# Roll layer, GpSimd stream: output-bias add split into column slices and interleaved with the gather issue, with a longer lag and a filler memset

A Trainium2 kernel in raw Bass, reviewed for correctness before it was run.

## The reference

~~~python
import numpy as np
import jax
import jax.numpy as jnp
def _softmax(x, axis=-1):
    return jax.nn.softmax(x, axis=axis)
def _gelu(x):
    return jax.nn.gelu(x, approximate=True)
def _silu(x):
    return jax.nn.silu(x)
def _sigmoid(x):
    return jax.nn.sigmoid(x)
def _layernorm(x, axis=-1, eps=1e-05):
    m = jnp.mean(x, axis=axis, keepdims=True)
    v = jnp.var(x, axis=axis, keepdims=True)
    return (x - m) / jnp.sqrt(v + eps)
def _scatter_add(tgt, idx, src, axis=0):
    return tgt.at[idx].add(src)
def _segment_sum(src, seg, n):
    return jax.ops.segment_sum(src, seg, n)
kernel_name = 'mk_early_fusion_d2_tok_img1024_r4_8a9f63'
def setup_inputs(seed: int=0):
    np.random.seed(seed)
    _w = jnp.asarray
    def _rec_inputs():
        import jax
        import jax.numpy as jnp
        _rk = jax.random.key(seed)
        x = -0.00016672 + 0.999947 * jax.random.normal(jax.random.fold_in(_rk, 1), (32, 3, 96, 96), jnp.float32)
        txt = -0.000196989 + 0.577976 * jax.random.normal(jax.random.fold_in(_rk, 2), (32, 32, 256), jnp.float32)
        return (x, txt)
    x, txt = _rec_inputs()
    def _L0_tok_setup():
        import jax, jax.numpy as jnp
        import numpy as np
        PATCH = 16
        D_MODEL = 256
        def patchify(imgs, p):
            n, c, H, W = imgs.shape
            h, w = (H // p, W // p)
            x = imgs.reshape(n, c, h, p, w, p)
            x = jnp.einsum('nchpwq->nhwpqc', x)
            return x.reshape(n, h * w, p * p * c)
        key = jax.random.key(seed)
        k1, k2, k3 = jax.random.split(key, 3)
        val = jax.random.normal(k1, (64, 3, 96, 96), dtype=jnp.float32)
        in_dim = PATCH * PATCH * 3
        bound = 1.0 / np.sqrt(in_dim)
        W = jax.random.uniform(k2, (D_MODEL, in_dim), dtype=jnp.float32, minval=-bound, maxval=bound)
        b = jax.random.uniform(k3, (D_MODEL,), dtype=jnp.float32, minval=-bound, maxval=bound)
        return {'val': val, 'W': W, 'b': b}
    _L0_tok_all = _L0_tok_setup()
    _L0_tok_in = {k: v for k, v in _L0_tok_all.items() if k in ('W', 'b')}
    del _L0_tok_all
    def _L0_attn_setup():
        import jax, jax.numpy as jnp
        import numpy as np
        D_MODEL = 256
        N_HEADS = 16
        WINDOW = 64
        SEQ = 1024
        BATCH = 1
        NEG_INF = -1e+30
        key = jax.random.key(seed)
        ks = jax.random.split(key, 5)
        scale = 0.02
        inp = {'x': jax.random.normal(ks[0], (BATCH, SEQ, D_MODEL), jnp.float32)}
        for i, name in enumerate(['Wq', 'Wk', 'Wv', 'Wo']):
            inp[name] = jax.random.normal(ks[1 + i], (D_MODEL, D_MODEL), jnp.float32) * scale
        for name in ['bq', 'bk', 'bv', 'bo']:
            inp[name] = jnp.zeros((D_MODEL,), jnp.float32)
        return inp
    _L0_attn_all = _L0_attn_setup()
    _L0_attn_in = {k: v for k, v in _L0_attn_all.items() if k in ('Wq', 'bq', 'Wk', 'bk', 'Wv', 'bv', 'Wo', 'bo')}
    del _L0_attn_all
    def _L0_ffn_setup():
        import jax, jax.numpy as jnp
        import numpy as np
        H = 256
        I = 128
        E = 64
        G = 8
        TOPK_GROUP = 4
        K = 8
        I_SH = 256
        SCALE = 2.5
        def _route(x, router_w, e_bias):
            T = x.shape[0]
            scores = jax.nn.sigmoid(x.astype(jnp.float32) @ router_w.T.astype(jnp.float32))
            sfc = jax.lax.stop_gradient(scores) + e_bias[None, :]
            group_scores = jax.lax.top_k(sfc.reshape(T, G, E // G), 2)[0].sum(-1)
            _, gidx = jax.lax.top_k(group_scores, TOPK_GROUP)
            gmask = jax.nn.one_hot(gidx, G, dtype=sfc.dtype).sum(1)
            smask = jnp.repeat(gmask, E // G, axis=1)
            masked = jnp.where(smask > 0, sfc, 0.0)
            _, topk_idx = jax.lax.top_k(masked, K)
            w = jnp.take_along_axis(scores, topk_idx, axis=1)
            w = w / (w.sum(-1, keepdims=True) + 1e-20)
            return (topk_idx, w * SCALE)
        key = jax.random.key(seed)
        ks = jax.random.split(key, 9)
        s = 0.02
        return {'hidden_states': jax.random.normal(ks[0], (2, 256, H), jnp.float32), 'router_w': jax.random.normal(ks[1], (E, H), jnp.float32) * s, 'e_bias': jnp.zeros((E,), jnp.float32), 'Wg': jax.random.normal(ks[2], (E, H, I), jnp.float32) * s, 'Wu': jax.random.normal(ks[3], (E, H, I), jnp.float32) * s, 'Wd': jax.random.normal(ks[4], (E, I, H), jnp.float32) * s, 'SWg': jax.random.normal(ks[5], (H, I_SH), jnp.float32) * s, 'SWu': jax.random.normal(ks[6], (H, I_SH), jnp.float32) * s, 'SWd': jax.random.normal(ks[7], (I_SH, H), jnp.float32) * s}
    _L0_ffn_all = _L0_ffn_setup()
    _L0_ffn_in = {k: v for k, v in _L0_ffn_all.items() if k in ('router_w', 'e_bias', 'Wg', 'Wu', 'Wd', 'SWg', 'SWu', 'SWd')}
    del _L0_ffn_all
    def _L1_attn_setup():
        import jax, jax.numpy as jnp
        import numpy as np
        EMBED_DIM = 256
        NUM_HEADS = 16
        HEAD_DIM = EMBED_DIM // NUM_HEADS
        SCALING = HEAD_DIM ** (-0.5)
        key = jax.random.key(seed)
        k1, k2, k3, k4, k5 = jax.random.split(key, 5)
        B, S, E, H = (2, 512, EMBED_DIM, NUM_HEADS)
        x = jax.random.normal(k1, (B, S, E), dtype=jnp.float32)
        W_A = jax.random.normal(k2, (H, E), dtype=jnp.float32) * E ** (-0.5)
        W_V = jax.random.normal(k3, (E, E), dtype=jnp.float32) * E ** (-0.5)
        W_O = jax.random.normal(k4, (E, E), dtype=jnp.float32) * E ** (-0.5)
        b_O = jax.random.normal(k5, (E,), dtype=jnp.float32) * 0.01
        return {'x': x, 'W_A': W_A, 'W_V': W_V, 'W_O': W_O, 'b_O': b_O}
    _L1_attn_all = _L1_attn_setup()
    _L1_attn_in = {k: v for k, v in _L1_attn_all.items() if k in ('W_A', 'W_V', 'W_O', 'b_O')}
    del _L1_attn_all
    def _L1_ffn_setup():
        import jax, jax.numpy as jnp
        import numpy as np
        B, S, D, F, E = (4, 512, 256, 1024, 8)
        key = jax.random.key(seed)
        ks = jax.random.split(key, 7)
        s1 = 1.0 / np.sqrt(D)
        s2 = 1.0 / np.sqrt(F)
        x = jax.random.normal(ks[0], (B, S, D), dtype=jnp.float32)
        W1 = jax.random.uniform(ks[1], (E, D, F), jnp.float32, -s1, s1)
        b1 = jax.random.uniform(ks[2], (E, F), jnp.float32, -s1, s1)
        W2 = jax.random.uniform(ks[3], (E, F, D), jnp.float32, -s2, s2)
        b2 = jax.random.uniform(ks[4], (E, D), jnp.float32, -s2, s2)
        Wr = jax.random.uniform(ks[5], (D, E), jnp.float32, -s1, s1)
        br = jax.random.uniform(ks[6], (E,), jnp.float32, -s1, s1)
        return {'x': x, 'W1': W1, 'b1': b1, 'W2': W2, 'b2': b2, 'Wr': Wr, 'br': br}
    _L1_ffn_all = _L1_ffn_setup()
    _L1_ffn_in = {k: v for k, v in _L1_ffn_all.items() if k in ('W1', 'b1', 'W2', 'b2', 'Wr', 'br')}
    del _L1_ffn_all
    return {'x': x, 'txt': txt, 'L0_tok_W': _L0_tok_in['W'], 'L0_tok_b': _L0_tok_in['b'], 'L0_attn_Wq': _L0_attn_in['Wq'], 'L0_attn_bq': _L0_attn_in['bq'], 'L0_attn_Wk': _L0_attn_in['Wk'], 'L0_attn_bk': _L0_attn_in['bk'], 'L0_attn_Wv': _L0_attn_in['Wv'], 'L0_attn_bv': _L0_attn_in['bv'], 'L0_attn_Wo': _L0_attn_in['Wo'], 'L0_attn_bo': _L0_attn_in['bo'], 'L0_ffn_router_w': _L0_ffn_in['router_w'], 'L0_ffn_e_bias': _L0_ffn_in['e_bias'], 'L0_ffn_Wg': _L0_ffn_in['Wg'], 'L0_ffn_Wu': _L0_ffn_in['Wu'], 'L0_ffn_Wd': _L0_ffn_in['Wd'], 'L0_ffn_SWg': _L0_ffn_in['SWg'], 'L0_ffn_SWu': _L0_ffn_in['SWu'], 'L0_ffn_SWd': _L0_ffn_in['SWd'], 'L1_attn_W_A': _L1_attn_in['W_A'], 'L1_attn_W_V': _L1_attn_in['W_V'], 'L1_attn_W_O': _L1_attn_in['W_O'], 'L1_attn_b_O': _L1_attn_in['b_O'], 'L1_ffn_W1': _L1_ffn_in['W1'], 'L1_ffn_b1': _L1_ffn_in['b1'], 'L1_ffn_W2': _L1_ffn_in['W2'], 'L1_ffn_b2': _L1_ffn_in['b2'], 'L1_ffn_Wr': _L1_ffn_in['Wr'], 'L1_ffn_br': _L1_ffn_in['br']}
def reference(x, txt, L0_tok_W, L0_tok_b, L0_attn_Wq, L0_attn_bq, L0_attn_Wk, L0_attn_bk, L0_attn_Wv, L0_attn_bv, L0_attn_Wo, L0_attn_bo, L0_ffn_router_w, L0_ffn_e_bias, L0_ffn_Wg, L0_ffn_Wu, L0_ffn_Wd, L0_ffn_SWg, L0_ffn_SWu, L0_ffn_SWd, L1_attn_W_A, L1_attn_W_V, L1_attn_W_O, L1_attn_b_O, L1_ffn_W1, L1_ffn_b1, L1_ffn_W2, L1_ffn_b2, L1_ffn_Wr, L1_ffn_br):
    import jax
    import jax.numpy as jnp
    def _L0_tok_ref(val, W, b):
        import jax, jax.numpy as jnp
        import numpy as np
        PATCH = 16
        D_MODEL = 256
        def patchify(imgs, p):
            n, c, H, W = imgs.shape
            h, w = (H // p, W // p)
            x = imgs.reshape(n, c, h, p, w, p)
            x = jnp.einsum('nchpwq->nhwpqc', x)
            return x.reshape(n, h * w, p * p * c)
        patches = patchify(val, PATCH)
        return jnp.einsum('nld,md->nlm', patches, W) + b
    def _L0_attn_ref(x, Wq, bq, Wk, bk, Wv, bv, Wo, bo):
        import jax, jax.numpy as jnp
        import numpy as np
        D_MODEL = 256
        N_HEADS = 16
        WINDOW = 64
        SEQ = 1024
        BATCH = 1
        NEG_INF = -1e+30
        B, S, D = x.shape
        H = N_HEADS
        hd = D // H
        q = (x @ Wq + bq).reshape(B, S, H, hd).transpose(0, 2, 1, 3)
        k = (x @ Wk + bk).reshape(B, S, H, hd).transpose(0, 2, 1, 3)
        v = (x @ Wv + bv).reshape(B, S, H, hd).transpose(0, 2, 1, 3)
        scale = 1.0 / jnp.sqrt(jnp.asarray(hd, x.dtype))
        scores = jnp.einsum('bhqd,bhkd->bhqk', q, k) * scale
        i = jnp.arange(S)[:, None]
        j = jnp.arange(S)[None, :]
        allowed = (j <= i) & (i - j < WINDOW)
        scores = jnp.where(allowed, scores, NEG_INF)
        attn = jax.nn.softmax(scores, axis=-1)
        out = jnp.einsum('bhqk,bhkd->bhqd', attn, v)
        out = out.transpose(0, 2, 1, 3).reshape(B, S, D)
        return out @ Wo + bo
    def _L0_ffn_ref(hidden_states, router_w, e_bias, Wg, Wu, Wd, SWg, SWu, SWd):
        import jax, jax.numpy as jnp
        import numpy as np
        H = 256
        I = 128
        E = 64
        G = 8
        TOPK_GROUP = 4
        K = 8
        I_SH = 256
        SCALE = 2.5
        def _route(x, router_w, e_bias):
            T = x.shape[0]
            scores = jax.nn.sigmoid(x.astype(jnp.float32) @ router_w.T.astype(jnp.float32))
            sfc = jax.lax.stop_gradient(scores) + e_bias[None, :]
            group_scores = jax.lax.top_k(sfc.reshape(T, G, E // G), 2)[0].sum(-1)
            _, gidx = jax.lax.top_k(group_scores, TOPK_GROUP)
            gmask = jax.nn.one_hot(gidx, G, dtype=sfc.dtype).sum(1)
            smask = jnp.repeat(gmask, E // G, axis=1)
            masked = jnp.where(smask > 0, sfc, 0.0)
            _, topk_idx = jax.lax.top_k(masked, K)
            w = jnp.take_along_axis(scores, topk_idx, axis=1)
            w = w / (w.sum(-1, keepdims=True) + 1e-20)
            return (topk_idx, w * SCALE)
        orig_shape = hidden_states.shape
        x = hidden_states.reshape(-1, orig_shape[-1])
        T = x.shape[0]
        topk_idx, topk_w = _route(x, router_w, e_bias)
        coef = jnp.zeros((T, E), topk_w.dtype).at[jnp.arange(T)[:, None], topk_idx].add(topk_w)
        g = jnp.einsum('th,ehi->tei', x, Wg)
        u = jnp.einsum('th,ehi->tei', x, Wu)
        h = jax.nn.silu(g) * u * coef[:, :, None]
        moe_out = jnp.einsum('tei,eih->th', h, Wd)
        shared = jax.nn.silu(x @ SWg) * (x @ SWu) @ SWd
        return (moe_out + shared).reshape(orig_shape)
    def _L1_attn_ref(x, W_A, W_V, W_O, b_O):
        import jax, jax.numpy as jnp
        import numpy as np
        EMBED_DIM = 256
        NUM_HEADS = 16
        HEAD_DIM = EMBED_DIM // NUM_HEADS
        SCALING = HEAD_DIM ** (-0.5)
        B, S, E = x.shape
        H, D = (NUM_HEADS, HEAD_DIM)
        z = jnp.einsum('bse,he->bsh', x, W_A) * SCALING
        z = jax.nn.softmax(z, axis=1)
        zp = jnp.transpose(z, (0, 2, 1))
        i = jnp.arange(S)[:, None]
        j = jnp.arange(S)[None, :]
        idx = (i - j) % S
        tril = (j <= i).astype(x.dtype)
        roll = zp[:, :, idx] * tril
        v = jnp.einsum('bse,fe->bsf', x, W_V).reshape(B, S, H, D)
        out = jnp.einsum('bhij,bjhd->bihd', roll, v).reshape(B, S, E)
        return jnp.einsum('bse,fe->bsf', out, W_O) + b_O
    def _L1_ffn_ref(x, W1, b1, W2, b2, Wr, br):
        import jax, jax.numpy as jnp
        import numpy as np
        B, S, D, F, E = (4, 512, 256, 1024, 8)
        b, s, d = x.shape
        e = Wr.shape[1]
        logits = x @ Wr + br
        idx = jnp.argmax(logits, axis=-1)
        probs = jax.nn.softmax(logits, axis=-1)
        gates = jnp.take_along_axis(probs, idx[..., None], axis=-1)[..., 0]
        xf = x.reshape(-1, d)
        idxf = idx.reshape(-1)
        gf = gates.reshape(-1)
        out = jnp.zeros_like(xf)
        for ei in range(e):
            h = jax.nn.gelu(xf @ W1[ei] + b1[ei], approximate=False)
            y = h @ W2[ei] + b2[ei]
            mask = (idxf == ei).astype(xf.dtype)
            out = out + y * (gf * mask)[:, None]
        return out.reshape(b, s, d)
    h = _L0_tok_ref(x, L0_tok_W, L0_tok_b)
    h = jnp.concatenate([h, txt], axis=1)
    h = h + _L0_attn_ref(_layernorm(h, axis=-1), L0_attn_Wq, L0_attn_bq, L0_attn_Wk, L0_attn_bk, L0_attn_Wv, L0_attn_bv, L0_attn_Wo, L0_attn_bo)
    h = h + _L0_ffn_ref(_layernorm(h, axis=-1), L0_ffn_router_w, L0_ffn_e_bias, L0_ffn_Wg, L0_ffn_Wu, L0_ffn_Wd, L0_ffn_SWg, L0_ffn_SWu, L0_ffn_SWd)
    h = h + _L1_attn_ref(_layernorm(h, axis=-1), L1_attn_W_A, L1_attn_W_V, L1_attn_W_O, L1_attn_b_O)
    h = h + _L1_ffn_ref(_layernorm(h, axis=-1), L1_ffn_W1, L1_ffn_b1, L1_ffn_W2, L1_ffn_b2, L1_ffn_Wr, L1_ffn_br)
    return h
_drawn_inputs = setup_inputs
def setup_inputs(seed=0):
    import zlib
    import numpy as np
    out = dict(_drawn_inputs(seed))
    spreads = {'L0_attn_bq': (0.0, 0.8),
     'L0_attn_bk': (0.0, 0.8),
     'L0_attn_bv': (0.0, 0.1),
     'L0_attn_bo': (0.0, 0.1),
     'L0_ffn_e_bias': (0.0, 0.391)}
    factors = {'L0_attn_Wq': 8.0,
     'L0_attn_Wk': 8.0,
     'L0_ffn_router_w': 3.403,
     'L0_ffn_Wg': 2.839,
     'L0_ffn_Wu': 2.828,
     'L0_ffn_Wd': 2.782,
     'L1_attn_b_O': 3.092,
     'L1_ffn_b1': 8.0,
     'L1_ffn_b2': 7.421,
     'L1_ffn_br': 2.724}
    for name, (base, spread) in spreads.items():
        noise = np.random.default_rng([zlib.crc32(name.encode()), seed]).standard_normal(out[name].shape)
        drawn = base * np.exp(spread * noise) if base else spread * noise
        out[name] = jnp.asarray(drawn.astype(out[name].dtype))
    for name, factor in factors.items():
        out[name] = (out[name] * factor).astype(out[name].dtype)
    return out
~~~

## The kernel before

This version passed the check below.

Parts that the change does not touch are left out, as marked.

~~~python
import concourse.bass as bass
from concourse import mybir
from contextlib import ExitStack
import numpy as np
P = 128
D = 256
DC = D // P
B = 32
NPATCH = 36
NTXT = 32
S = NPATCH + NTXT
T = B * S
NT = T // P
PIN = 768
PC = PIN // P
H = 16
HD = D // H
HC = H // DC
WINDOW = 64
NEG = -1e30
EPS = 1e-5
E0, K0, I0 = 64, 8, 128
G0, KG = 8, 4
SCALE0 = 2.5
REPLACED = -3e38
# ... lines 26 to 29 left out
NDFT = 2 * S - 1
NF = S
TOK0 = T // 2
EBLK = 8
ABLK = 4
UNITS = ABLK * DC
HOT_BUFS = 3
SHARED_EARLY = 8
HOT_PARTS = [(0, 6), (6, 12), (12, NT)]
GUESSED = (0, E1 // 2)
# ... lines 40 to 44 left out
ALU = mybir.AluOpType
LN_EXP_SET = 6
ACT = mybir.ActivationFunctionType
AX = mybir.AxisListType
def constants():
# ... lines 50 to 57 left out
    parts = {
        "ident": np.eye(P),
        "before": (p < np.arange(P)[None, :]) * 1.0,
        "iota": np.tile(np.arange(SLOTS0)[None, :], (P, 1)),
# ... lines 62 to 65 left out
        "group_before": np.tile((g[None, :] < g[:, None]).reshape(1, -1) * 1.0, (P, 1)),
        "head_of": (p // HD == np.arange(HC)[None, :]) * 1.0,
        "down_from": np.tile(E1 - np.arange(E1)[None, :], (P, 1)),
# ... lines 69 to 83 left out
def early_fusion(nc, a, out, upto=99):
    ctx = ExitStack()
    with ctx:
        k = {}
        def sb(name, shape, dt=fp32, stack=ctx):
            return stack.enter_context(nc.sbuf_tensor(name, shape, dt))
# ... lines 90 to 102 left out
        x_rows_1 = nc.dram_tensor("m1_x_rows", (T, D), fp32).ap()
        h_rows_1 = nc.dram_tensor("m1_h_rows", (T, D + 1), fp32).ap()
# ... lines 105 to 118 left out
def sems(nc, k, prefix, names):
    made = [nc.alloc_semaphore(f"{prefix}_{n}") for n in names.split()]
# ... lines 121 to 128 left out
def embed_and_norm(nc, a, k):
    h, xn, xT, cst = k["h"], k["xn"], k["xT"], k["cst"]
    NB = B // EBLK
    COLS = EBLK * NPATCH
    ENDS = [(i + 1) * EBLK * S // P for i in range(NB)]
    BATCHES = list(zip([0] + ENDS[:-1], ENDS))
    with ExitStack() as st:
# ... lines 136 to 143 left out
        ps = st.enter_context(nc.psum_tensor("emb_ps", [P, 2, 512], fp32))
        pt = st.enter_context(nc.psum_tensor("emb_pt", [P, 3, 512], fp32))
        pn = st.enter_context(nc.psum_tensor("emb_pn", [P, 3, 512], fp32))
# ... lines 147 to 151 left out
        PARTS = 3
        PCS = PC // PARTS
# ... lines 154 to 158 left out
        with nc.Block() as block:
# ... lines 160 to 216 left out
            def _(pe):
# ... lines 218 to 240 left out
                def turn_back(i):
                    for t in range(*BATCHES[i]):
                        pe.wait_ge(normed, t + 1)
                        if t >= 3:
                            pe.wait_ge(turn_moved, t - 2)
# ... lines 246 to 259 left out
            def _(dve):
                for i in range(NB):
# ... lines 262 to 276 left out
                    for t in range(lo, hi):
                        nc.vector.tensor_scalar(xn[:, t, :], h[:, t, :], mv[:, t, 0:1], rstd[:, t:t + 1],
                                                ALU.subtract, ALU.mult).then_inc(normed, 1)
def window_attention(nc, a, k, m, aT, wo):
    h, xT = k["h"], k["xT"]
    ident = k["const"]("ident")
    NBLK = B // ABLK
    CB = ABLK * S
    VW = HD + 1
    with ExitStack() as st:
# ... lines 287 to 300 left out
        pscore = s_attn.enter_context(nc.psum_tensor("wa_scores", [P, 2, 2, 512], fp32))
        pturn = s_attn.enter_context(nc.psum_tensor("wa_turn", [P, 2, 512], fp32))
        pout = s_attn.enter_context(nc.psum_tensor("wa_out", [P, 512], fp32))
        pjob = s_attn.enter_context(nc.psum_tensor("wa_job", [P, 512], fp32))
# ... lines 305 to 308 left out
        def four(ap):
            return ap.rearrange("q (g m) n -> q g m n", g=2)
        def jobs(step, first, last):
            before = ("v", step) if step < ABLK else None
            behind = (("q1", "k1")[step], 1) if step < 2 else (("q0", "k0")[step - 4], 0) if step in (4, 5) and not last else None
            late = None if first and step < 4 else ("out", step)
            return [before, behind, late]
        def numbered(first, last):
            n, table = 0, []
            for step in range(UNITS):
# ... lines 319 to 330 left out
        PRO = 2
# ... lines 332 to 338 left out
        with nc.Block() as block:
# ... lines 340 to 347 left out
            def _(pool):
# ... lines 349 to 351 left out
                pool.wait_ge(w_in, 112)
                def add_bias(t):
                    nc.gpsimd.tensor_tensor(h[:, t, :], h[:, t, :], bo[:, :], ALU.add).then_inc(biased, 1)
                def body(blk, table):
                    for step in range(UNITS):
# ... lines 357 to 558 left out
def places(k, st, name, E, K, n_slots):
    sb = lambda n, s, d=fp32: k["sb"](f"{name}_{n}", s, d, st)
    return dict(
        E=E, K=K, n_slots=n_slots, token="token" if K == K0 else "token_1",
# ... lines 563 to 617 left out
def count_places(nc, dve, link, r, pcount, ptotal, ranks_ready, totals_ready):
    E, K = r["E"], r["K"]
# ... lines 620 to 641 left out
def tile_experts(nc, k, link, r, counted):
    E = r["E"]
# ... lines 644 to 660 left out
def attention_and_mixture_0(nc, a, k):
    with ExitStack() as st:
        sb = lambda n, s, d=fp32: k["sb"](f"m0_{n}", s, d, st)
        x_rows = nc.dram_tensor("m0_x_rows", (T, D), fp32).ap()
        y_rows = nc.dram_tensor("m0_y_rows", (SLOTS0 * P, D), fp32).ap()
# ... lines 666 to 684 left out
def join_and_route(nc, k, m, r, aT, wo):
# ... lines 686 to 690 left out
    BATCHES = [(0, 2), (2, 6), (6, 10), (10, 14), (14, NT)]
    batch_of = {t: n for n, (lo, hi) in enumerate(BATCHES) for t in range(lo, hi)}
    with ExitStack() as rs:
# ... lines 694 to 706 left out
        best8 = rb("best8", [P, NT, 8])
        r["lo_is"], r["lo_hot"] = rb("lo_is", [P, HOT_BUFS, K0, P], fp16), rb("lo_hot", [P, HOT_BUFS, K0, P], fp16)
        r["hi_hot"] = rb("hi_hot", [P, HOT_BUFS, K0, SLOTS0], fp16)
        gate_act = rb("gate_act", [P, 2, D])
        up_sb = rb("up_sb", [P, 2, D])
        hid = rb("hid", [P, 2, D])
        down_sb = rb("down_sb", [P, 2, D])
        pup = rs.enter_context(nc.psum_tensor("m0_pup", [P, 2, 512], fp32))
        pdown = rs.enter_context(nc.psum_tensor("m0_pdown", [P, 2, 512], fp32))
        pcount = rs.enter_context(nc.psum_tensor("m0_pcount", [P, 3, 512], fp32))
        ptable = rs.enter_context(nc.psum_tensor("m0_ptable", [P, 512], fp32))
        pproj, pturn = pup, pdown
        prow = pcount[0:1, 2, 128:128 + 2 * P]
        (projected, added, stated, measured, eps_set, rooted, inverted, normed, turned, turn_moved, rows_out, logits, scored,
         chain, chosen_ready, summed, set_up, ranks, totals, hot, hot_used, tabled, experts_counted, row_turned, up_done,
         low_found, low_ready, up_moved, hid_ready, down_done, down_moved, shared_added) = sems(
            nc, k, "m0r", "projected added stated measured eps_set rooted inverted normed turned turn_moved rows_out logits "
            "scored chain chosen_ready summed set_up ranks totals hot hot_used tabled experts_counted row_turned up_done "
            "low_found low_ready up_moved hid_ready down_done down_moved shared_added")
        with nc.Block() as block:
            @block.sync
            def _(sp):
                for t in range(NT):
                    sp.wait_ge(normed, t + 1)
                    sp.dma_start(x_rows[t * P:(t + 1) * P, :], xn[:, t, :]).then_inc(rows_out, 16)
                sp.wait_ge(rows_out, NT * 16)
            @block.gpsimd
            def _(pool):
# ... lines 735 to 739 left out
                nc.gpsimd.memset(r["zeros"][:, :], 0.0).then_inc(set_up, 1)
                pool.wait_ge(normed, NT)
                for t in range(SHARED_EARLY):
                    pool.wait_ge(up_moved, t + 1)
# ... lines 744 to 787 left out
            def _(pe):
# ... lines 789 to 795 left out
                def turn(t):
                    pe.wait_ge(normed, t + 1)
                    if t >= 2:
                        pe.wait_ge(turn_moved, t - 1)
# ... lines 800 to 810 left out
                BEHIND = 4
                for i in range(NT + BEHIND):
                    if i < NT:
                        project(i)
                    for lo, hi in BATCHES:
                        if i == hi - 1 + BEHIND:
                            for t in range(lo, hi):
                                turn(t)
# ... lines 819 to 826 left out
                def counts_of_bank(bank):
                    for u in range(7):
                        t, n = bank * 8 + u, 7 - u
                        last = bank == 0 and u == 6
                        mm = nc.tensor.matmul(pcount[:, bank, (u + 1) * E0:8 * E0], ones_b[:, :],
                                              chosen_b[:, t, :].unsqueeze(1).broadcast_to([P, n, E0]), start=False, stop=last)
                    return mm
                def counts_of_sums():
# ... lines 835 to 872 left out
            def _(dve):
# ... lines 874 to 882 left out
                def normalise(n):
# ... lines 884 to 888 left out
                    for t in range(lo, hi):
                        nc.vector.tensor_scalar(xn[:, t, :], h[:, t, :], mv[:, t, 0:1], rstd[:, t:t + 1],
                                                ALU.subtract, ALU.mult).then_inc(normed, 1)
                for i in range(NT + 3):
                    if i < NT:
# ... lines 894 to 901 left out
                done = [0]
                def link(ins):
                    done[0] += 1
                    ins.then_inc(chain, 1)
                    dve.wait_ge(chain, done[0])
                vt = nc.vector.tensor_tensor
                dve.wait_ge(routing_in, 80)
                dve.wait_ge(scored, 3)
                link(vt(biased[:, :, :], score[:, :, :], e_bias[:, :].unsqueeze(1).broadcast_to([P, NT, E0]), ALU.add))
                b8 = biased[:, :, :].rearrange("p t (g e) -> p (t g) e", g=G0)
                vt(top1[:, :, :], b8[:, :, 0:4], b8[:, :, 4:8], ALU.max)
                link(vt(low1[:, :, :], b8[:, :, 0:4], b8[:, :, 4:8], ALU.min))
# ... lines 914 to 935 left out
                for t in range(NT):
                    last = nc.vector.max(best8[:, t, :], biased[:, t, :])
                link(last)
                for t in range(NT):
                    last = nc.vector.match_replace(r["rank"][:, t, :], best8[:, t, :], biased[:, t, :], REPLACED)
                link(last)
                nc.vector.tensor_scalar(r["chosen_b"][:, :, :], r["rank"][:, :, :], REPLACED, None, ALU.is_equal)\
                    .then_inc(chosen_ready, 1)
# ... lines 944 to 968 left out
def one_hots_0(nc, dve, r, low_found, low_ready, hot, hot_used):
    def hots(out, n, pair):
        by_pair = r["iota_h"][:, 0:n].rearrange("p (n two) -> p n two", two=2)
        return nc.vector.tensor_tensor(out.rearrange("p k (n two) -> p k n two", two=2),
                                       by_pair.unsqueeze(1).broadcast_to([P, K0, n // 2, 2]),
                                       pair.unsqueeze(2).broadcast_to([P, K0, n // 2, 2]), ALU.is_equal)
    for t in range(NT):
        u = t % HOT_BUFS
# ... lines 977 to 982 left out
def gather_table_0(nc, pe, r, ptable, hot, low_ready, hot_used, tabled, tiles=range(NT)):
    for t in tiles:
        u = t % HOT_BUFS
        pe.wait_ge(hot, t + 1)
        pe.wait_ge(low_ready, t + 1)
        for kk in range(K0):
            mm = nc.tensor.matmul(ptable[:, 0:r["n_slots"]], r["lo_hot"][:, u, kk, :], r["hi_hot"][:, u, kk, :],
                                  start=(t == 0 and kk == 0), stop=(t == NT - 1 and kk == K0 - 1))
        mm.then_inc(tabled if t == NT - 1 else hot_used, 1)
def expert_tiles_0(nc, a, k, ids, tile_expert_row, x_rows, y_rows, r, coef, wt):
    ident = k["const"]("ident")
    R = 8
    ROUNDS = SLOTS0 // R
    UNROLL = 4
    assert (ROUNDS - 1) % UNROLL == 0
    UP = DC * 2 * I0
    W = UP + D
    with ExitStack() as es:
# ... lines 1001 to 1007 left out
        y = sb("y", [P, R, D])
        same = sb("same", [P, K0, E0])
        wsum = sb("wsum", [P, NT])
        pturn = es.enter_context(nc.psum_tensor("x0_pturn", [P, 2, 512], fp32))
        pup = es.enter_context(nc.psum_tensor("x0_pup", [P, 2, 512], fp32))
        pdown = es.enter_context(nc.psum_tensor("x0_pdown", [P, 2, 512], fp32))
# ... lines 1014 to 1018 left out
        with nc.Block() as block:
# ... lines 1020 to 1025 left out
            def _(sp):
# ... lines 1027 to 1031 left out
                for s in range(R):
                    sp.dma_start(w[:, s, :], rows_of(held[s])).then_inc(w_in[s], 16)
                late = k["late"]
                for name in ("w_a", "w_v", "w_o", "wr"):
                    sp.dma_start(late[name][:, :, :], a[name]).then_inc(late_in, 16)
                sp.dma_start(late["b_o"][:, :], a["b_o"].broadcast_to([P, D])).then_inc(late_in, 16)
                sp.dma_start(late["br"][:, :], a["br"].broadcast_to([P, E1])).then_inc(late_in, 16)
                for n in range(1, ROUNDS):
                    for s in range(R):
# ... lines 1041 to 1046 left out
            def _(pool):
                def take_ids(n, s):
                    nc.gpsimd.tensor_copy(idx[:, s:s + 1], ids[:, bass.ds(s * ROUNDS + n, 1)]).then_inc(indexed, 1)
                def body(first, n):
                    for s in range(R):
                        ahead, at = (n, s + 1) if s + 1 < R else (n + 1, 0)
                        if not first or s + 1 == R:
                            pool.wait_ge(x_in[at], ahead * 16)
# ... lines 1055 to 1065 left out
            def _(pe):
# ... lines 1067 to 1090 left out
                def body(first, n):
                    for s in range(R):
                        turn(first, n, s)
                        if not (first and s < 1):
                            up(n * R + s - 1, (s - 1) % R, n if s else n - 1, first and s < 3)
                        if not (first and s < 2):
                            down(n * R + s - 2, (s - 2) % R, first)
# ... lines 1098 to 1102 left out
            def _(act):
# ... lines 1104 to 1116 left out
                def body(first, n, second=False):
                    for s in range(R):
# ... lines 1119 to 1122 left out
                        if not (first and s < 3):
                            store_y(n if s >= 3 else n - 1, (s - 3) % R)
                body(True, 0)
                body(False, 1, True)
# ... lines 1127 to 1137 left out
            def _(dve):
# ... lines 1139 to 1149 left out
                done = [0]
                def link(ins):
                    done[0] += 1
                    ins.then_inc(weighed, 1)
                    dve.wait_ge(weighed, done[0])
                def choice_part(t, part):
# ... lines 1156 to 1158 left out
                    if part == 0:
                        ins = nc.vector.tensor_tensor(same[:, :, :], r["rank"][:, t, :].unsqueeze(1).broadcast_to([P, K0, E0]),
                                                      r["slot8"][:, t, :].unsqueeze(2).broadcast_to([P, K0, E0]),
                                                      ALU.is_equal)
                    elif part == 1:
                        ins = nc.vector.tensor_tensor(same[:, :, :], same[:, :, :],
                                                      coef[:, t, :].unsqueeze(1).broadcast_to([P, K0, E0]), ALU.mult)
                    else:
                        ins = nc.vector.tensor_reduce(wt[:, t, :], same[:, :, :], AX.X, ALU.add)
                    ins.then_inc(weighed, 1)
                    done[0] = n + 1
                AHEAD = 4
                SPREAD = [(t, part) for t in range(AHEAD, NT) for part in range(3)]
# ... lines 1172 to 1180 left out
                def body(first, n, second=False):
                    for s in range(R):
                        if not (first and s < 1):
                            multiply(first or (second and s == 0), n * R + s - 1, (s - 1) % R)
                        if not (first and s < 2):
                            move_down(first or (second and s < 2), n * R + s - 2, (s - 2) % R, n if s >= 2 else n - 1)
                        if isinstance(n, int) and 0 <= n * R + s - 1 < len(SPREAD):
                            choice_part(*SPREAD[n * R + s - 1])
                assert (1 + UNROLL) * R - 1 >= len(SPREAD)
                body(True, 0)
                body(False, 1, True)
                for n in range(2, 1 + UNROLL):
                    body(False, n)
                with dve.Fori(1 + UNROLL, ROUNDS - UNROLL + 1, UNROLL) as n:
                    for u in range(UNROLL):
                        body(False, n + u)
                multiply(False, SLOTS0 - 1, R - 1)
                move_down(False, SLOTS0 - 2, R - 2, ROUNDS - 1)
                move_down(False, SLOTS0 - 1, R - 1, ROUNDS - 1)
def roll_layer(nc, a, k, r, wt, y_rows, shared_up, shared_down):
    h, xn, xT, late, logit1 = k["h"], k["xn"], k["xT"], k["late"], k["logit1"]
    x_rows = k["x_rows_1"]
    ident = k["const"]("ident")
    fwd = [k["const"]("fwd_re"), k["const"]("fwd_im")]
    inv = [k["const"]("inv_re"), k["const"]("inv_im")]
    GI = 4
    NG = B // GI
    GC = GI * S
    CP = 2 * S
    YR = 4
    def tiles_in(g):
        if not 0 <= g < NG:
            return []
        return list(range(0 if g == 0 else 2 * g + 1, 2 * g + 3))
    def tiles_out(g):
        if not 0 <= g < NG:
            return []
        return list(range(2 * g, NT if g == NG - 1 else 2 * g + 2))
    def pairs_out(g):
        ts = tiles_out(g)
        return [(ts[n] // 2, ts[n:n + 2]) for n in range(0, len(ts), 2)]
    STEPS = NG + 3
    turns, batches = [], []
    for i in range(STEPS):
        for kind, ts in (("in", tiles_in(i - 1)), ("out", tiles_out(i - 3))):
            turns += [(kind, t) for t in ts]
            if ts:
                batches.append((kind, ts[0]))
    turn_at = {key: n for n, key in enumerate(turns)}
    batch_at = {key: n for n, key in enumerate(batches)}
    with ExitStack() as st:
        sb = lambda n, s, d=fp32: k["sb"](f"rl_{n}", s, d, st)
        idx = sb("idx", [P, NT * K0], u32)
        y = sb("y", [P, YR, K0, D])
        eps = sb("eps", [P, 1])
        stats, mv = (sb(n, [P, 2, NT, w]) for n, w in (("stats", 6), ("mv", 2)))
        std, rstd, shift = (sb(n, [P, 2, NT]) for n in ("std", "rstd", "shift"))
        z = sb("z", [H, GI, S])
        zpeak, zsum = sb("zpeak", [H, GI]), sb("zsum", [H, GI])
        zt = sb("zt", [S, GI, H])
        zf = sb("zf", [NF, 2, 2, GI, H])
        v = sb("v", [S, 2, GI, D])
        term = sb("term", [NF, 2, 4, 2 * D])
        prod = sb("prod", [NF, 2, 2, 2, D])
        aT = xT
        x4 = sb("x4", [P, 3, D])
        pz = st.enter_context(nc.psum_tensor("rl_pz", [P, 512], fp32))
        po = st.enter_context(nc.psum_tensor("rl_po", [P, 512], fp32))
        pt = st.enter_context(nc.psum_tensor("rl_pt", [P, 512], fp32))
        pr = st.enter_context(nc.psum_tensor("rl_pr", [P, 2, D], fp32))
        pv = st.enter_context(nc.psum_tensor("rl_pv", [P, 2, D], fp32))
        pf = st.enter_context(nc.psum_tensor("rl_pf", [P, 3, 512], fp32))
        plog = po[:, GC:GC + NT * E1]
        (indexed, set_up, added, in_measured, out_measured, logged, rooted, scaled, normed, turned, turn_moved, z_done, z_moved,
         z_shifted, exped, z_normed, z_turned, zt_moved, zf_done, zf_moved, v_done, v_moved, forwarded, terms, multiplied,
         inverted, out_moved, projected, proj_added, logits, rows_out, chain, biased) = sems(
            nc, k, "rl", "indexed set_up added in_measured out_measured logged rooted scaled normed turned turn_moved z_done "
            "z_moved z_shifted exped z_normed z_turned zt_moved zf_done zf_moved v_done v_moved forwarded terms multiplied "
            "inverted out_moved projected proj_added logits rows_out chain biased")
        sh_up, sh_gated, sh_hid, sh_down, sh_added = sems(nc, k, "rl", "sh_up sh_gated sh_hid sh_down sh_added")
        SHARED = list(range(SHARED_EARLY, NT))
        LATE = len(SHARED)
        sh_gate, sh_hidden = x4[:, 0, :], x4[:, 1:3, :]
        sh_pdown = [pr[:, 0, :], pv[:, 0, :]]
        y_in = ring_sems(nc, k, "rl_y_in", YR)
        weights_in, = sems(nc, k, "rl", "weights_in")
        w1, w2, _, _ = k["late_weights"]
        with nc.Block() as block:
            @block.sync
            def _(sp):
                for g in range(NG):
                    if g == NG - 4:
                        for s, e in enumerate(GUESSED):
                            sp.dma_start(w1[:, s, :, :], a["w1"][e]).then_inc(weights_in, 16)
                            sp.dma_start(w2[:, s, :, :], a["w2"][e]).then_inc(weights_in, 16)
                    for t in tiles_out(g):
                        sp.wait_ge(normed, turn_at["out", t] + 1)
                        sp.dma_start(x_rows[t * P:(t + 1) * P, :], xn[:, t, :]).then_inc(rows_out, 16)
                        sp.dma_start(k["h_rows_1"][t * P:(t + 1) * P, 0:D], h[:, t, :]).then_inc(rows_out, 16)
                sp.wait_ge(rows_out, 2 * NT * 16)
                sp.wait_ge(weights_in, 64)
            @block.gpsimd
            def _(pool):
                nc.gpsimd.tensor_copy(idx[:, :], r["slot"][:, :, :].rearrange("p t k -> p (t k)")).then_inc(indexed, 1)
                nc.gpsimd.memset(eps[:, :], EPS).then_inc(set_up, 1)
                pool.wait_ge(indexed, 1)
                def add_bias(t):
                    pool.wait_ge(normed, turn_at["in", t] + 1)
                    nc.gpsimd.tensor_tensor(h[:, t, :], h[:, t, :], late["b_o"][:, :], ALU.add).then_inc(biased, 1)
                BEHIND = 4
                paced = []
                for n in range(LATE + 2):
                    if n < LATE:
                        paced.append((sh_up, n + 1))
                    if n >= 2:
                        paced.append((sh_down, n - 1))
                for t in range(NT):
                    if t >= YR:
                        pool.wait_ge(added, (t - YR + 1) * K0)
                    for kk in range(K0):
                        n = t * K0 + kk
                        if 1 <= n <= len(paced):
                            pool.wait_ge(*paced[n - 1])
                        nc.gpsimd.indirect_dma_start(y[:, t % YR, kk, :], None, y_rows,
                                                     bass.IndirectOffsetOnAxis(ap=idx[:, n:n + 1], axis=0))\
                            .then_inc(y_in[t % YR], 16)
                    if t >= BEHIND:
                        add_bias(t - BEHIND)
                for t in range(NT - BEHIND, NT):
                    add_bias(t)
            @block.tensor
            def _(pe):
                def turn(kind, t):
                    n = turn_at[kind, t]
                    pe.wait_ge(normed, n + 1)
                    if n:
                        pe.wait_ge(turn_moved, n)
                    for c in range(DC):
                        mm = nc.tensor.transpose(pt[:, c * P:(c + 1) * P], xn[:, t, c * P:(c + 1) * P], ident)
                    mm.then_inc(turned, 1)
                def mix_logits(g):
                    pe.wait_ge(turn_moved, turn_at["in", tiles_in(g)[-1]] + 1)
                    if g:
                        pe.wait_ge(zf_moved, g)
                    for c in range(DC):
                        mm = nc.tensor.matmul(pz[0:H, 0:GC], late["w_a"][:, c, :], xT[:, c, g * GC:(g + 1) * GC],
                                              start=(c == 0), stop=(c == DC - 1))
                    mm.then_inc(z_done, 1)
                def values(g, p):
                    j = g * 2 + p
                    if j:
                        pe.wait_ge(v_moved, j)
                    for b in range(2):
                        n = j * 2 + b
                        for c in range(DC):
                            mm = nc.tensor.matmul(pv[0:S, b, :], xT[:, c, n * S:(n + 1) * S], late["w_v"][:, c, :],
                                                  start=(c == 0), stop=(c == DC - 1))
                    mm.then_inc(v_done, 1)
                def forward(g, p, part):
                    n = (g * 2 + p) * 2 + part
                    pe.wait_ge(v_moved, g * 2 + p + 1)
                    if n >= 3:
                        pe.wait_ge(terms, 2 * (n - 2))
                    nc.tensor.matmul(pf[0:NF, n % 3, :], fwd[part], v[:, g % 2, 2 * p:2 * p + 2, :].rearrange("s b n -> s (b n)"),
                                     start=True, stop=True).then_inc(forwarded, 1)
                def turn_mix(g):
                    pe.wait_ge(z_normed, g + 1)
                    for b in range(GI):
                        mm = nc.tensor.transpose(pz[0:S, b * H:(b + 1) * H], z[:, b, :], ident[0:H, 0:H])
                    mm.then_inc(z_turned, 1)
                def forward_mix(g):
                    pe.wait_ge(zt_moved, g + 1)
                    for part in range(2):
                        mm = nc.tensor.matmul(pz[0:NF, (1 + part) * GI * H:(2 + part) * GI * H], fwd[part],
                                              zt[:, :, :].rearrange("s b m -> s (b m)"), start=True, stop=True)
# ... lines 1356 to 1368 left out
                def project(g, m, ts):
# ... lines 1370 to 1372 left out
                    for s, t in enumerate(ts):
                        for c in range(DC):
                            mm = nc.tensor.matmul(pr[:, s, :], aT[:, c, t * P:(t + 1) * P], late["w_o"][:, c, :],
                                                  start=(c == 0), stop=(c == DC - 1))
                    mm.then_inc(projected, 1)
# ... lines 1378 to 1394 left out
                def choose(t):
                    pe.wait_ge(turn_moved, turn_at["out", t] + 1)
                    for c in range(DC):
                        mm = nc.tensor.matmul(plog[:, t * E1:(t + 1) * E1], x4[:, t % 3, c * P:(c + 1) * P],
                                              late["wr"][:, c, :], start=(c == 0), stop=(c == DC - 1))
                    mm.then_inc(logits, 1)
                def shared_first(n):
# ... lines 1402 to 1478 left out
            def _(act):
# ... lines 1480 to 1495 left out
                def root(kind, ts):
                    which, a, z = int(kind == "out"), ts[0], ts[-1] + 1
                    act.wait_ge(out_measured if which else in_measured, z)
                    nc.scalar.activation(std[:, which, a:z], mv[:, which, a:z, 1], ACT.Ln, bias=eps[:, 0:1])\
                        .then_inc(logged, 1)
                    act.wait_ge(logged, batch_at[kind, ts[0]] + 1)
                    nc.scalar.activation(rstd[:, which, a:z], std[:, which, a:z], ACT.Exp, scale=-0.5).then_inc(rooted, 1)
                def normalise(kind, ts):
                    which = int(kind == "out")
                    act.wait_ge(scaled, batch_at[kind, ts[0]] + 1)
                    for t in ts:
                        nc.scalar.activation(xn[:, t, :], h[:, t, :], ACT.Identity, bias=shift[:, which, t:t + 1],
                                             scale=rstd[:, which, t:t + 1]).then_inc(normed, 1)
                def move_turned(kind, t):
                    act.wait_ge(turned, turn_at[kind, t] + 1)
                    if kind == "in":
                        nc.scalar.activation(xT[:, :, t * P:(t + 1) * P], pt[:, 0:D].rearrange("p (c n) -> p c n", c=DC),
                                             ACT.Copy).then_inc(turn_moved, 1)
                    else:
                        if t >= 3:
                            act.wait_ge(logits, t - 2)
# ... lines 1517 to 1536 left out
                tables = mybir.InstLoadActFuncSet(name=nc.get_next_instruction_name(), engine=mybir.EngineType.Activation,
                                                  act_func_set_id=LN_EXP_SET, ins=[], outs=[])
                nc.scalar.add_instruction(tables)
                for i in range(STEPS):
                    g1, g2, g3 = i - 1, i - 2, i - 3
                    has1, has2 = 0 <= g1 < NG, 0 <= g2 < NG
                    ins, outs = tiles_in(g1), tiles_out(g3)
                    if has2 and not has1:
                        move_out(g2, 0)
# ... lines 1546 to 1550 left out
                        continue
                    if ins:
                        root("in", ins)
                        normalise("in", ins)
                    for t in ins:
                        move_turned("in", t)
                    if outs:
# ... lines 1558 to 1575 left out
            def _(dve):
                done = [0]
                def link(ins):
                    done[0] += 1
                    ins.then_inc(chain, 1)
                    dve.wait_ge(chain, done[0])
                def combine(t):
                    dve.wait_ge(y_in[t % YR], (t // YR + 1) * K0 * 16)
                    for kk in range(K0):
                        if kk:
                            dve.wait_ge(added, t * K0 + kk)
                        nc.vector.scalar_tensor_tensor(h[:, t, :], y[:, t % YR, kk, :], wt[:, t, kk:kk + 1], h[:, t, :],
                                                       ALU.mult, ALU.add).then_inc(added, 1)
                    dve.wait_ge(added, (t + 1) * K0)
                def measure(kind, t):
                    which = int(kind == "out")
                    link(nc.vector.bn_stats(stats[:, which, t, :], h[:, t, :]))
                    nc.vector.bn_aggr(mv[:, which, t, :], stats[:, which, t, :])\
                        .then_inc(out_measured if which else in_measured, 1)
                def scale(kind, ts):
                    which, a, z = int(kind == "out"), ts[0], ts[-1] + 1
                    dve.wait_ge(rooted, batch_at[kind, a] + 1)
                    dve.wait_ge(out_measured if which else in_measured, z)
                    nc.vector.scalar_tensor_tensor(shift[:, which, a:z], mv[:, which, a:z, 0], -1.0, rstd[:, which, a:z],
                                                   ALU.mult, ALU.mult).then_inc(scaled, 1)
# ... lines 1601 to 1611 left out
                def add_projected(m, ts):
                    dve.wait_ge(projected, m + 1)
                    dve.wait_ge(biased, ts[-1] + 1)
                    nc.vector.tensor_tensor(h[:, ts[0]:ts[-1] + 1, :], h[:, ts[0]:ts[-1] + 1, :], pr[:, 0:len(ts), :],
                                            ALU.add).then_inc(proj_added, 1)
# ... lines 1617 to 1641 left out
                def shared_add(n):
                    t = SHARED[n]
                    dve.wait_ge(sh_down, n + 1)
                    nc.vector.tensor_tensor(h[:, t, :], h[:, t, :], sh_pdown[n % 2], ALU.add).then_inc(sh_added, 1)
                def shared(first, last):
                    for n in range(first, last):
                        if n < LATE:
                            shared_hidden(n)
# ... lines 1650 to 1690 left out
                link(nc.vector.tensor_tensor(logit1[:, :, :], plog.rearrange("p (t e) -> p t e", e=E1),
                                             late["br"][:, :].unsqueeze(1).broadcast_to([P, NT, E1]), ALU.add))
def mixture_1(nc, a, k):
    h = k["h"]
    with ExitStack() as st:
# ... lines 1696 to 1715 left out
        with ExitStack() as rs:
# ... lines 1717 to 1722 left out
            prank = rs.enter_context(nc.psum_tensor("m1_prank", [P, 512], fp32))[:, 0:NT * E1]
            ptotal = rs.enter_context(nc.psum_tensor("m1_ptotal", [P, 512], fp32))[:, 0:NT * E1]
            ptable = rs.enter_context(nc.psum_tensor("m1_ptable", [P, 512], fp32))
            prow = rs.enter_context(nc.psum_tensor("m1_prow", [1, 512], fp32))
# ... lines 1727 to 1729 left out
            with nc.Block() as block:
# ... lines 1731 to 1762 left out
                def _(dve):
                    done = [0]
                    def link(ins):
                        done[0] += 1
                        ins.then_inc(chain, 1)
                        dve.wait_ge(chain, done[0])
                    vt = nc.vector.tensor_tensor
# ... lines 1770 to 1798 left out
def expert_tiles_1(nc, a, k, r, ids, ids_out, tile_expert_row, x_rows, w1, w2, b1, b2):
    ident = k["const"]("ident")
    R = 2
    ROUNDS = SLOTS1 // R
    UNROLL = 5
    assert (ROUNDS - 2) % UNROLL == 0
    HB = 4
    with ExitStack() as es:
# ... lines 1807 to 1812 left out
        pturn = es.enter_context(nc.psum_tensor("x1_pturn", [P, R, 512], fp32))
        pup = es.enter_context(nc.psum_tensor("x1_pup", [P, R, FC1 // HB, 512], fp32))
        pdown = es.enter_context(nc.psum_tensor("x1_pdown", [P, R, 512], fp32))
# ... lines 1816 to 1823 left out
        with nc.Block() as block:
# ... lines 1825 to 1831 left out
            def _(sp):
# ... lines 1833 to 1841 left out
                def body(first, n):
                    for s in range(R):
                        e = sp.value_load(tile_expert_row[0:1, bass.ds(s * ROUNDS + n, 1)], min_val=0, max_val=E1 - 1)
                        if first:
                            fresh = e != GUESSED[s]
                        else:
                            held = sp.value_load(tile_expert_row[0:1, bass.ds(s * ROUNDS + n - 1, 1)],
                                                 min_val=0, max_val=E1 - 1)
# ... lines 1850 to 1859 left out
            def _(pool):
# ... lines 1861 to 1879 left out
                AHEAD = R + 1
# ... lines 1881 to 1944 left out
            def _(act):
                def body(first, n):
                    for s in range(R):
# ... lines 1948 to 1955 left out
                        for f in range(FC1):
# ... lines 1957 to 1960 left out
                            if f % HB == HB - 1:
                                ins.then_inc(hid_ready, 1)
                rounds(act, body)
            @block.vector
# ... lines 1965 to 1978 left out
_INPUTS = ["patches", "txt", "tok_w", "tok_b", "wq", "wk", "wv", "wo", "bq", "bk", "bv", "bo",
# ... lines 1980 to 2012 left out
def kernel(**inputs):
# ... lines 2014 to 2018 left out
    for name in _INPUTS:
        v = np.ascontiguousarray(laid[name])
        arrays[f"in_{name}"] = v
        handles[name] = nc.dram_tensor(f"in_{name}", v.shape, mybir.dt.from_np(v.dtype), kind="ExternalInput").ap()
    out = nc.dram_tensor("out_h", (T, D), fp32, kind="ExternalOutput").ap()
# ... lines 2024 to 2027 left out
~~~

## The change

The GpSimd queue of the roll layer issues eight indirect gathers per token tile and also adds the output bias to `h`. The change cuts each bias add inside the gather loop into eight 32-column slices and places one after each gather, so that compute paces the gathers instead of following each burst of eight. For the first six tiles, where no bias is due yet, a small memset of a scratch tensor `hold` takes the slice's place. The lag between gather and bias grows from four tiles to six, so the queue is less likely to stall on `normed`.

~~~diff
--- before.py
+++ after.py
@@ -1232,8 +1232,9 @@
         sb = lambda n, s, d=fp32: k["sb"](f"rl_{n}", s, d, st)
         idx = sb("idx", [P, NT * K0], u32)
         y = sb("y", [P, YR, K0, D])
         eps = sb("eps", [P, 1])
+        hold = sb("hold", [P, D // K0])
         stats, mv = (sb(n, [P, 2, NT, w]) for n, w in (("stats", 6), ("mv", 2)))
         std, rstd, shift = (sb(n, [P, 2, NT]) for n in ("std", "rstd", "shift"))
         z = sb("z", [H, GI, S])
         zpeak, zsum = sb("zpeak", [H, GI]), sb("zsum", [H, GI])
@@ -1283,12 +1284,22 @@
             def _(pool):
                 nc.gpsimd.tensor_copy(idx[:, :], r["slot"][:, :, :].rearrange("p t k -> p (t k)")).then_inc(indexed, 1)
                 nc.gpsimd.memset(eps[:, :], EPS).then_inc(set_up, 1)
                 pool.wait_ge(indexed, 1)
-                def add_bias(t):
-                    pool.wait_ge(normed, turn_at["in", t] + 1)
-                    nc.gpsimd.tensor_tensor(h[:, t, :], h[:, t, :], late["b_o"][:, :], ALU.add).then_inc(biased, 1)
-                BEHIND = 4
+                SLICE = D // K0
+                def add_bias(t, first, last):
+                    a, z = first * SLICE, last * SLICE
+                    ins = nc.gpsimd.tensor_tensor(h[:, t, a:z], h[:, t, a:z], late["b_o"][:, a:z], ALU.add)
+                    if last == K0:
+                        ins.then_inc(biased, 1)
+                def pause(t, kk):
+                    if t < BEHIND:
+                        nc.gpsimd.memset(hold[:, :], 0.0)
+                    else:
+                        if kk == 0:
+                            pool.wait_ge(normed, turn_at["in", t - BEHIND] + 1)
+                        add_bias(t - BEHIND, kk, kk + 1)
+                BEHIND = 6
                 paced = []
                 for n in range(LATE + 2):
                     if n < LATE:
                         paced.append((sh_up, n + 1))
@@ -1303,12 +1314,12 @@
                             pool.wait_ge(*paced[n - 1])
                         nc.gpsimd.indirect_dma_start(y[:, t % YR, kk, :], None, y_rows,
                                                      bass.IndirectOffsetOnAxis(ap=idx[:, n:n + 1], axis=0))\
                             .then_inc(y_in[t % YR], 16)
-                    if t >= BEHIND:
-                        add_bias(t - BEHIND)
+                        pause(t, kk)
                 for t in range(NT - BEHIND, NT):
-                    add_bias(t)
+                    pool.wait_ge(normed, turn_at["in", t] + 1)
+                    add_bias(t, 0, K0)
             @block.tensor
             def _(pe):
                 def turn(kind, t):
                     n = turn_at[kind, t]
~~~

## The check

The check is the build for the chip, then a run in the instruction-level simulator with its race detector on. The run must end, and the outputs must be finite and agree with the reference within bounds. The ways it can end:

A. it passes
B. a data race: two accesses to the same memory (SBUF, PSUM or DRAM) that nothing orders, a PSUM bank conflict among them
C. a semaphore race: a wait that different increments can meet, or an increment or clear that is not ordered with a wait and can change what the wait sees
D. deadlock or hang: instructions wait on each other for ever, whether the build finds the cycle, the simulator stops, or the run times out
E. NaN or inf turns up in an output or on the way
F. wrong values: finite, but they differ from the reference by more than the check allows
G. a read of memory that was never written or still holds another tile's data, or an access out of bounds
H. the build refuses the kernel: no space, an operand or instruction that the hardware rules do not allow, or a check of the builder such as low-precision accumulation
I. the chip stops the program with an error

## The review, before the run

**Sizes.** `T` is 2176, so `NT = 17`. `K0 = 8` gives `SLICE = 32`, and eight slices cover columns 0 to 255 exactly once. Tiles 0–10 are biased inside the loop at t = 6..16. Tiles 11–16 are biased in the tail with `add_bias(t, 0, K0)`. Each tile takes the `last == K0` branch once, so `biased` ends at 17 in tile order, as before.

**`h` against ACT.** Slice 0 follows `pool.wait_ge(normed, turn_at["in", t - BEHIND] + 1)`, so ACT has finished reading `h[:, t-6, :]`. DVE's combine and statistics precede that through the same chain. Slices 1–7 come later on the same queue, so one wait is enough.

**`h` against DVE.** `add_projected` waits `biased >= ts[-1] + 1`, and only the eighth slice increments it. Slices 0–6 rely on in-order completion. Each Q7 core works first-in first-out, and an instruction completes only when all eight cores are done. The last slice's completion therefore covers the earlier ones. The passing code relies on the same rule on DVE with `link(last)` after 17 `max` instructions. The slices touch disjoint bytes, so there is no read-after-write between them.

**Deadlock, gathers.** Formerly tile t's gathers sat behind the bias of t-5. Now kk = 1..7 of tile t sit behind `normed` for t-6, which is weaker.

**Deadlock, bias.** `biased` for tile u is now produced at t = u+6, after `pool.wait_ge(added, (t - YR + 1) * K0)`. That needs tiles 0..u+2 combined, where it used to need 0..u. Output group g needs u = 2g+1, so tiles through 2g+3 must be combined. `tiles_in(g+1)` is [2g+3, 2g+4] and is normalised at step g+2, one step before the group is output at g+3. Part of the DVE step order is not shown, but this leaves a step of margin.

The `normed` count also includes output turns:
- At t = 13 the wait is for in-tile 7, turn 9, so outputs 0 and 1 must be done. They need `biased >= 2`, reached at t = 7.
- At t = 16 the wait is for in-tile 10, turn 14. Outputs 2 and 3 need `biased >= 4`, reached at t = 9.
- In the tail, in-tile 15 is turn 25 and needs outputs 8 and 9, hence `biased >= 10`, reached at t = 15.

No cycle appears. The `paced` waits cover gather indices 1..18 (tiles 0–2), before any bias wait.

**`y` ring.** The `added` wait, slot index and `y_in` counts are unchanged.

**`hold`: the least trusted place.** `nc.gpsimd.memset(hold[:, :], 0.0)` runs 48 times on the same bytes with no semaphore. Nothing reads `hold`, so this is purely write-after-write on one engine. Each core rewrites its own 16 partitions in queue order, so the hardware order is sound. The Trainium skill's GPSIMD Engine Reference warns of a Pool instruction reading what a different core wrote, which does not happen here. The remaining risk is a detector that demands a semaphore even between two writes of one queue. The kernel links its same-engine read-after-write chains, and the visible code does not settle the write-after-write case.

**Release of `hold`.** Later bias adds on the same queue increment `biased`, and DVE waits for them. The memsets are therefore finished before the bytes are reused.

**Build.** `hold` costs 128 bytes per partition. `a` and `z` are local to `add_bias`, so the outer names survive. `BEHIND` is bound before `pause` is first called. All operands are in SBUF and start at partition 0.

**Numerics.** The same fp32 add is done once per element. No new uninitialised reads arise.

Chances: A 71%, B 17%, C 2%, D 5%, E 0.5%, F 1.5%, G 1%, H 1.5%, I 0.5%.

Forecast: A

## The result

The version failed with a data race.

~~~text
RaceCondition: Single-core race (core 0)
WRITE(rl_hold) without proper synchronization with prior op WRITE(rl_hold) which is Pool instruction #525, but this WRITE is only synchronized with Pool instructions through #522.
Prior Instruction I-10684 :  PL Memset out=[dt.float32@rl_hold_set:[[32, 128], [1, 32]]] mode=Const constant=0 
Current Instruction I-10689 :  PL Memset out=[dt.float32@rl_hold_set:[[32, 128], [1, 32]]] mode=Const constant=0 
~~~

## The repair

A later version passed the same check. Against the failing version:

~~~diff
--- before.py
+++ after.py
@@ -1228,18 +1228,19 @@
                 batches.append((kind, ts[0]))
     turn_at = {key: n for n, key in enumerate(turns)}
     batch_at = {key: n for n, key in enumerate(batches)}
     with ExitStack() as st:
         sb = lambda n, s, d=fp32: k["sb"](f"rl_{n}", s, d, st)
         idx = sb("idx", [P, NT * K0], u32)
         y = sb("y", [P, YR, K0, D])
         eps = sb("eps", [P, 1])
         hold = sb("hold", [P, D // K0])
+        held, = sems(nc, k, "rl", "held")
         stats, mv = (sb(n, [P, 2, NT, w]) for n, w in (("stats", 6), ("mv", 2)))
         std, rstd, shift = (sb(n, [P, 2, NT]) for n in ("std", "rstd", "shift"))
         z = sb("z", [H, GI, S])
         zpeak, zsum = sb("zpeak", [H, GI]), sb("zsum", [H, GI])
         zt = sb("zt", [S, GI, H])
         zf = sb("zf", [NF, 2, 2, GI, H])
         v = sb("v", [S, 2, GI, D])
         term = sb("term", [NF, 2, 4, 2 * D])
         prod = sb("prod", [NF, 2, 2, 2, D])
@@ -1287,19 +1288,20 @@
                 pool.wait_ge(indexed, 1)
                 SLICE = D // K0
                 def add_bias(t, first, last):
                     a, z = first * SLICE, last * SLICE
                     ins = nc.gpsimd.tensor_tensor(h[:, t, a:z], h[:, t, a:z], late["b_o"][:, a:z], ALU.add)
                     if last == K0:
                         ins.then_inc(biased, 1)
                 def pause(t, kk):
                     if t < BEHIND:
-                        nc.gpsimd.memset(hold[:, :], 0.0)
+                        nc.gpsimd.memset(hold[:, :], 0.0).then_inc(held, 1)
+                        pool.wait_ge(held, t * K0 + kk + 1)
                     else:
                         if kk == 0:
                             pool.wait_ge(normed, turn_at["in", t - BEHIND] + 1)
                         add_bias(t - BEHIND, kk, kk + 1)
                 BEHIND = 6
                 paced = []
                 for n in range(LATE + 2):
                     if n < LATE:
                         paced.append((sh_up, n + 1))
~~~

## Which parts matter

Each of these was run through the same check:

- only the part of the repair at lines 1237 to 1237 (from `stats, mv = (sb(n, [P, 2, NT, w]) for n, w in (("stats", 6), ("mv", 2)`) of the failing version: failed with a data race, as before

## Why

The fault is one line in `pause`, for every tile with `t < BEHIND`:

`nc.gpsimd.memset(hold[:, :], 0.0)`

It runs 6 × 8 = 48 times. Each run writes all 128 partitions and all 32 columns of `hold`. It increments no semaphore, so no later instruction can wait on it directly. Nothing orders one memset before the next except their place in the Pool queue, and the detector does not accept that for these writes of the same bytes.

The message says this directly. Both instructions are `PL Memset` with the same output pattern, 128 partitions by 32 elements. The prior write is Pool instruction #525. The current write is synchronised only through #522.

The numbers fit the first two memsets, if each compute instruction and each gather counts as one and waits do not count. The block then opens as follows:

- the copy into `idx` is #522;
- the memset of `eps` is #523;
- the first gather is #524;
- the first `hold` memset is #525;
- the second gather is #526, and the second `hold` memset comes after it.

`pool.wait_ge(indexed, 1)` waits for the copy, which gives "through #522". The pacing wait before the second gather is on `sh_up`. It evidently adds no Pool instruction beyond #522. This count is a reading: the message does not state how it numbers instructions. The fault is the same for any two neighbouring memsets with no wait that covers the first.

The repair has three lines:

- `held, = sems(nc, k, "rl", "held")` allocates a semaphore. Run alone, it failed with a data race as before, so it only enables the other two.
- `.then_inc(held, 1)` makes each memset signal its completion.
- `pool.wait_ge(held, t * K0 + kk + 1)` holds the Pool queue until that memset is done. The memset at tile `t`, slice `kk` is number `t * K0 + kk + 1`, so the waits run from 1 to 48 and match the increments exactly. Only this one instruction increments `held`, so each wait is met by exactly one count.

The increment and the wait were not run separately. By the code both are needed: an increment that nobody waits on orders nothing, and the wait without the increment would never be met.

For the check this is a full cure, since every write to `hold` is now ordered after the one before. For the data it changes nothing. Every memset writes 0.0, and no printed line reads `hold`. It does change timing: the queue now stalls for each memset before it goes on to the next gather. The runs show no timings.

The rest of the change is untouched by the repair and passed with it. That covers the seven unsignalled bias slices per tile in the gather loop, the single increment on the eighth, the lag of six tiles and the longer wait chain. The slices write disjoint columns, and in the check the `biased` wait on the eighth was enough for DVE's later access to the whole tile.

The evidence does not settle whether other remedies would pass. Writing a fresh region of `hold` on each call, or dropping the filler memset, would also remove the overlapping writes. Neither was run.

## On a chip

Probably no harm; only the checker is shown to object. The Trainium skill's GPSIMD Engine Reference says core k serves its own 16 partitions of every instruction and starts the next one when its share is finished, so each byte of `hold` is rewritten in order by one core, always with zero and with no reader. This is inferred from that page and the code; no chip run is shown.

## The review in hindsight

The review found the exact line, the 48 repeats, the write-after-write pair and the risk: "The remaining risk is a detector that demands a semaphore even between two writes of one queue." It then forecast A and gave B 17%.

What went wrong is the weight the forecast gave to "Each core rewrites its own 16 partitions in queue order, so the hardware order is sound." The skill page supports that sentence, but it answers a question about the chip, while the check includes a race detector that does not accept queue order for these two Pool writes. The forecast leaned on queue order also counting in the detector for two Pool writes of the same bytes.

The review said the visible code does not settle the case. The printed code has one precedent for queue order, on another engine: the matmuls of one accumulation group write the same PSUM bytes with no wait between them. For SBUF writes it leans the other way. In `combine`, DVE writes `h[:, t, :]` eight times and waits `added` before each write after the first, though a read is involved there too. On this same Pool queue, the copy into `idx` is followed by `pool.wait_ge(indexed, 1)` before its use. The old `add_bias` wrote each tile only once. So the repeated unsignalled write was a new pattern on the Pool queue that nothing in the printed part of the passing version vouched for.

The remaining analysis held: the bias slices, the `biased` counts and the deadlock arithmetic all stand in the version that passed.

## What to carry to other kernels

When a change adds a filler, delay or scratch instruction, check its output like any other buffer: if the same bytes are written again, look for a semaphore wait or an explicit drain that orders the second write after the first, even on one engine and even if nothing reads them (matmuls that write the same PSUM bytes pass here without one). Allocating a semaphore is not enough; look for an increment on the write, or on a later compute instruction of the same engine, and a wait that reaches it before the next write. Disjoint slices on one queue passed here with a single increment on the last one, so between these Pool writes it was the overlap that called for the wait; a read of bytes written earlier needs its own check.
